# A change to a kernel

A Trainium2 kernel in raw Bass. Each change is traced through the code before it is run; then its result is given, and at the end why.

## The inputs

From the reference program:

~~~python
kernel_name = 'mk_decoder_postln_d2_seqx_r8_d26d7b'
~~~

The reference program's inputs, by name, type and shape:

~~~text
x: float32 [8, 256, 256]
ctx_2048: float32 [8, 64, 256]
L0_attn_in_proj_w: float32 [10272, 256]
L0_attn_conv_w: float32 [6144, 1, 4]
L0_attn_conv_b: float32 [6144]
L0_attn_dt_bias: float32 [32]
L0_attn_A_log: float32 [32]
L0_attn_D: float32 [32]
L0_attn_norm_w: float32 [4096]
L0_attn_out_proj_w: float32 [256, 4096]
L0_xattn_Wq: float32 [256, 256]
L0_xattn_bq: float32 [256]
L0_xattn_Wkv: float32 [256, 512]
L0_xattn_bkv: float32 [512]
L0_xattn_Wp: float32 [256, 256]
L0_xattn_bp: float32 [256]
L0_ffn_gate_w: float32 [704, 256]
L0_ffn_up_w: float32 [704, 256]
L0_ffn_down_w: float32 [256, 704]
L0_ffn_gate_s: float32 [704]
L0_ffn_up_s: float32 [704]
L0_ffn_down_s: float32 [256]
L1_attn_w_norm: float32 [256]
L1_attn_w_qkv: float32 [384, 256]
L1_attn_w_out: float32 [256, 256]
L1_xattn_Wq: float32 [256, 256]
L1_xattn_Wk: float32 [256, 256]
L1_xattn_Wv: float32 [256, 256]
L1_ffn_gate_w: float32 [64, 256]
L1_ffn_w_gate_up: float32 [64, 352, 256]
L1_ffn_w_down: float32 [64, 256, 176]
L1_ffn_ws_gate_up: float32 [704, 256]
L1_ffn_ws_down: float32 [256, 352]
~~~

## The kernel

This version passes the check below. Parts that the changes do not touch are left out, as marked.

~~~python
from contextlib import ExitStack
import numpy as np
import concourse.bass as bass
import concourse.mybir as mybir
F32 = mybir.dt.float32
BF16 = mybir.dt.bfloat16
ALU = mybir.AluOpType
ACT = mybir.ActivationFunctionType
AX = mybir.AxisListType
P = 128
E = 256
KE = E // P
B, S = 8, 256
T = B * S
NT = T // P
TPB = S // P
LN_EPS = 1e-5
LEAD = B + 1
H, HP, N, G, CK = 32, 128, 128, 8, 4
I = H * HP
HG = H // G
# ... lines 22 to 25 left out
GH = G // 2
NP = B // 2
class Resident:
    def __init__(self, nc, ctx):
        def sb(name, shape, dt):
            return ctx.enter_context(nc.sbuf_tensor(name, shape, dt))
        self.x = sb("x_rows", [P, NT, E], F32)
        self.xT = sb("x_cols", [P, KE, T], F32)
        self.ident = sb("ident", [P, P], F32)
        self.identb = sb("identb", [P, P], BF16)
        self.ones = sb("ones", [P, P], F32)
        self.norm_sems = [ctx.enter_context(nc.semaphore(f"norm_{name}"))
                          for name in ("varied", "rooted", "normed", "turned", "kept", "stored")]
        self.mhalf = sb("mhalf", [P, TPB * 32], F32)
        self.blank = sb("blank", [P, ROW], F32)
        self.tiles = nc.dram_tensor("moe_tiles", ((TILES + RING) * P, ROW), F32, kind="Internal").ap()
# ... lines 42 to 47 stand in the diff
        def _(pool):
            for one in sems:
                pool.sem_clear(one)
def forget(pool, r):
    for one in r.spent:
        pool.sem_clear(one)
    r.spent.clear()
def setup_stage(nc, a, r):
    with ExitStack() as ctx, ExitStack() as ctx2:
        loaded = ctx.enter_context(nc.semaphore("setup_loaded"))
# ... lines 58 to 61 left out
        def _(sp):
            sp.dma_start(r.xT[:], a["xT"].rearrange("(k p) t -> p k t", p=P)).then_inc(loaded, 16)
# ... lines 64 to 66 left out
        def _(pool):
            pool.memset(r.ident[:], 0.0)
            pool.memset(r.ones[:], 1.0)
# ... lines 70 to 83 left out
def mamba_stage(nc, a, r):
    with ExitStack() as ctx:
        def sb(name, shape, dt=F32):
            return ctx.enter_context(nc.sbuf_tensor(name, shape, dt))
        def sem(name):
            return ctx.enter_context(nc.semaphore(name))
        cum_rows = nc.dram_tensor("cum_rows", (H, T), F32, kind="Internal").ap()
        cb = sb("cb", [P, NP * GH, 2, TRI])
        dtc = sb("dtc", [P, NT, 2 * H])
        mamba_dt(nc, a, r, cum_rows, dtc)
        for half in range(2):
            mamba_bc(nc, a, r, half, cb)
            mamba_heads(nc, a, r, half, cum_rows, dtc, cb)
def mamba_dt(nc, a, r, cum_rows, dtc):
    with ExitStack() as ctx, ExitStack() as ctx2:
        ctx.callback(lambda: clear(nc, sems))
        def sb(name, shape, dt=F32):
            return ctx.enter_context(nc.sbuf_tensor(name, shape, dt))
        sems = []
        def sem(name):
            sems.append(ctx.enter_context(nc.semaphore(name)))
            return sems[-1]
# ... lines 106 to 111 left out
        ones = sb("dt_ones", [H, S])
        ps = [ctx.enter_context(nc.psum_tensor(f"ps_dt{i}", [P, 512], F32)) for i in range(4)]
        pt = [ctx.enter_context(nc.psum_tensor(f"ps_dtt{i}", [P, 8, 2 * H], F32)) for i in range(2)]
        loaded = sem("dt_loaded")
# ... lines 116 to 121 left out
        turned = sem("dt_turned")
# ... lines 123 to 132 left out
        def _(pe):
# ... lines 134 to 143 left out
            mm.then_inc(turned, 1)
# ... lines 145 to 153 left out
        def _(dve):
# ... lines 155 to 172 left out
            dve.wait_ge(turned, 1)
# ... lines 174 to 184 left out
class Pair:
    def __init__(self, g2, at):
        self.pg, self.q = divmod(at, B // 2)
        self.g2, self.g = g2, g2 * 2 + self.pg
        self.n, self.par = g2 * B + at, at % 2
def pair_turns(eng, slot, ahead):
    def turn(g2, at, last):
        g2, at = (g2, at) if at < B else (g2 + 1, at - B)
        return Pair(g2, at)
    def groups(g2, last):
        for at in range(B):
            slot([turn(g2, at + k, last) if not (last and at + k >= B) else None for k in range(ahead + 1)])
# ... lines 197 to 201 left out
def mamba_bc(nc, a, r, half, cb):
    with ExitStack() as ctx, ExitStack() as ctx2:
        ctx.callback(lambda: clear(nc, sems))
        def sb(name, shape, dt=F32):
            return ctx.enter_context(nc.sbuf_tensor(f"b{half}_{name}", shape, dt))
        sems = []
        def sem(name):
            sems.append(ctx.enter_context(nc.semaphore(f"b{half}_{name}")))
            return sems[-1]
# ... lines 211 to 219 left out
        loaded = [sem(f"bc_loaded{i}") for i in range(2)]
        masked = sem("bc_mask")
        projected = sem("bc_projected")
        tapped = sem("bc_tapped")
        convolved = sem("bc_convolved")
        silued = sem("bc_silued")
# ... lines 226 to 230 left out
        def loads(eng, s):
            if s.q == 0:
                eng.wait_ge(loaded[s.pg], (s.g2 + 1) * 32)
        @block.sync
        def _(sp):
            with sp.Fori(0, GH // 2) as g2:
                for pg in range(2):
                    sp.wait_ge(crossed, LEAD + (g2 * 2 + pg - 1) * (B // 2))
                    sp.dma_start(w[pg][:], a["w_bc"][half * GH + g2 * 2 + pg]).then_inc(loaded[pg], 16)
                    sp.dma_start(par[pg][:], a["bc_par"][half * GH + g2 * 2 + pg]).then_inc(loaded[pg], 16)
        @block.gpsimd
        def _(pool):
# ... lines 243 to 248 left out
            def slot(s):
                pool.wait_ge(kept, LEAD + s[0].n + 1)
                for u in range(2):
                    pool.tensor_tensor(rows(s[0], u), rows(s[0], u), mask[:], ALU.mult)
            pair_turns(pool, slot, 0)
        @block.tensor
        def _(pe):
            for sm in (projected, crossed):
                pe.drain().then_inc(sm, LEAD)
            def project(s):
                loads(pe, s)
                pe.wait_ge(convolved, LEAD + (s.n - 1) * BC)
                for c in range(BC):
# ... lines 262 to 264 left out
                    mm.then_inc(projected, 1)
            def cross(s):
                pe.wait_ge(silued, LEAD + (s.n + 1) * BC)
# ... lines 268 to 273 left out
            def slot(s):
                if s[2]:
                    project(s[2])
                if s[0]:
                    cross(s[0])
            pair_turns(pe, slot, AHEAD)
        @block.scalar
        def _(act):
            for sm in (tapped, silued, kept):
                act.drain().then_inc(sm, LEAD)
            def tap(s):
                loads(act, s)
                act.wait_ge(silued, LEAD + (s.n - 1) * BC)
                for c in range(BC):
                    act.wait_ge(projected, LEAD + s.n * BC + c + 1)
                    act.activation(pre[s.par][c][:], ps[s.par][c][:], ACT.Identity,
                                   bias=par[s.pg][:, c, CK:CK + 1], scale=par[s.pg][:, c, CK - 1:CK]).then_inc(tapped, 1)
            def silu(s):
                act.wait_ge(crossed, LEAD + s.n - 1)
                for c in range(BC):
                    act.wait_ge(convolved, LEAD + s.n * BC + c + 1)
                    act.activation(bc[s.par][c][:], pre[s.par][c][:], ACT.Silu).then_inc(silued, 1)
# ... lines 296 to 300 left out
            def slot(s):
                if s[2]:
                    tap(s[2])
                if s[0]:
                    keep(s[0])
                if s[1]:
                    silu(s[1])
            pair_turns(act, slot, AHEAD)
        @block.vector
        def _(dve):
            dve.drain().then_inc(convolved, LEAD)
            def slot(s):
                s = s[0]
                loads(dve, s)
                for c in range(BC):
                    dve.wait_ge(tapped, LEAD + s.n * BC + c + 1)
# ... lines 317 to 343 stand in the diff
        def sb(name, shape, dt=F32):
            return ctx.enter_context(nc.sbuf_tensor(f"h{half}_{name}", shape, dt))
        def psum(name, shape):
            return ctx.enter_context(nc.psum_tensor(f"h{half}_{name}", shape, F32))
        sems = []
        def sem(name):
            sems.append(ctx.enter_context(nc.semaphore(f"h{half}_{name}")))
            return sems[-1]
        XG = 2
        TW = 2 * TPB
        w_in = [sb(f"w{i}", [P, KE, HG, XG, HP], F32) for i in range(2)]
        w_out = [sb(f"wo{i}", [P, HG, E]) for i in range(2)]
        par = [sb(f"par{i}", [P, HG, NPAR]) for i in range(2)]
        dskip = [sb(f"d{i}", [P, HG]) for i in range(2)]
        cumb = [sb(f"cumb{i}", [P, HG, 2, S]) for i in range(2)]
        sel = [sb(f"sel{i}", [P, TW, 2, HG]) for i in range(2)]
        decay = [sb(f"decay{i}", [P, 2, TRI]) for i in range(HG)]
        pre = [sb(f"pre{i}", [P, 2, S]) for i in range(2)]
        xs = [sb(f"xs{i}", [P, 2 * S]) for i in range(HG)]
        gate = [sb(f"gate{i}", [P, 2 * S]) for i in range(HG)]
        halves = sb("halves", [P, HG])
        tz = [sb(f"tz{i}", [P, 2 * S]) for i in range(2)]
        tx = [sb(f"tx{i}", [P, 2 * S]) for i in range(2)]
# ... lines 367 to 374 stand in the diff
        pz = psum("pz", [P, 2 * S])
        pxt = psum("pxt", [P, TW, HP])
        py = psum("py", [P, 2, S])
        po = [psum(f"po{i}", [P, TPB, E]) for i in range(2)]
        pss = psum("pss", [P, 512])
        loaded = [sem(f"loaded{i}") for i in range(2)]
        cums = [sem(f"cums{i}") for i in range(2)]
        scaled = sem("wout_scaled")
        picked = sem("picked")
        argued = sem("argued")
        decayed = sem("decayed")
        projected = sem("projected")
        gprojected = sem("gprojected")
        tapped = sem("tapped")
        gated = sem("gated")
        opened = sem("opened")
        tanhed = sem("tanhed")
        convolved = sem("convolved")
        silued = sem("silued")
        turned = sem("turned")
        weighed = sem("weighed")
        matched = sem("matched")
# ... lines 397 to 628 stand in the diff
    with ExitStack() as ctx:
        def sb(name, shape, dt=F32):
            return ctx.enter_context(nc.sbuf_tensor(f"{tag}_{name}", shape, dt))
        stats = [sb(f"stats{i}", [P, U, 6]) for i in range(2)]
        mv = [sb(f"mv{i}", [P, U, 2]) for i in range(2)]
        rstd = [sb(f"rstd{i}", [P, U]) for i in range(2)]
        pt = [[ctx.enter_context(nc.psum_tensor(f"{tag}_pt{i}{k}", [P, U * P], F32)) for k in range(KE)] for i in range(2)]
        varied, rooted, normed, turned, kept, stored = r.norm_sems
        block = ctx.enter_context(nc.Block())
        TURNS = NT // U
        at = index * TURNS
        @block.vector
        def _(dve):
# ... lines 642 to 650 left out
            for t in range(TURNS):
                if t + 1 < TURNS:
                    moments(t + 1)
                dve.wait_ge(rooted, at + t + 1)
# ... lines 655 to 659 left out
        def _(pool):
            forget(pool, r)
            for t in range(TURNS):
                pool.wait_ge(varied, at + t + 1)
                pool.tensor_tensor(rstd[t % 2][:], mv[t % 2][:, :, 1], r.mhalf[:, 0:U], ALU.pow).then_inc(rooted, 1)
# ... lines 665 to 673 left out
        def _(pe):
            for t in range(TURNS):
# ... lines 676 to 680 left out
                mm.then_inc(turned, 1)
        @block.scalar
        def _(act):
            for t in range(TURNS):
                act.wait_ge(turned, at + t + 1)
# ... lines 686 to 688 left out
XH, XD = 16, E // 16
M = B * 64
KM = M // P
QS = 64
# ... lines 693 to 704 left out
        def sb(name, shape, dt=F32):
            return ctx.enter_context(nc.sbuf_tensor(name, shape, dt))
# ... lines 707 to 714 left out
def xattn0_context(nc, a, r, keysT, vals, wq, wp, bq, bp):
    with ExitStack() as ctx, ExitStack() as ctx2:
        ctx.callback(lambda: clear(nc, sems))
        def sb(name, shape, dt=F32):
            return ctx.enter_context(nc.sbuf_tensor("xc_" + name, shape, dt))
# ... lines 720 to 722 left out
        def sem(name):
            sems.append(ctx.enter_context(nc.semaphore("xc_" + name)))
            return sems[-1]
# ... lines 726 to 731 left out
        parts = sb("parts", [P, KM * XH, QS], BF16)
        ks = sb("ks", [P, KM * XH])
        kr = sb("kr", [P, KM * XH])
        vb = sb("vb", [P, KE, M])
# ... lines 736 to 741 left out
        loaded = sem("loaded")
        multiplied = sem("multiplied")
        split = sem("split")
        turned = sem("turned")
# ... lines 746 to 760 left out
        def _(pe):
# ... lines 762 to 772 left out
            for m in range(KM):
                for h2 in range(XH // 2):
                    at = m * XH + 2 * h2
                    mm = pe.transpose(pt[m][:, h2 * P:(h2 + 1) * P],
                                      parts[:, at:at + 2, :].rearrange("p a c -> p (a c)"), r.identb[:])
            mm.then_inc(turned, 1)
# ... lines 779 to 783 left out
            mm.then_inc(turned, 1)
        @block.vector
        def _(dve):
            dve.wait_ge(loaded, 9 * 16)
            dve.memset(parts[:], 0.0)
# ... lines 789 to 802 left out
            for part in range(3):
                dve.drain()
                dve.tensor_copy(parts[:, :, part * XD:(part + 1) * XD], resh)
                dve.drain()
                if part < 2:
                    dve.tensor_tensor(resh, resh, parts[:, :, part * XD:(part + 1) * XD], ALU.subtract)
            dve.nop().then_inc(split, 1)
            for f in range(KE):
                dve.tensor_scalar(vb[:, f, :], pv[f][:], bv[:, f:f + 1], None, ALU.add)
            dve.drain()
            dve.tensor_reduce(vs[:], vb[:], AX.X, ALU.max, apply_absolute_value=True)
            dve.drain()
            fake_quant_scales(dve, vs[:], vr[:], vs[:], 1.0 / 127, 1.0)
            for f in range(KE):
                dve.tensor_scalar(vb[:, f, :], vb[:, f, :], vr[:, f:f + 1], ROUND, ALU.mult, ALU.add)
                dve.tensor_scalar(wp[:, f, :], wp[:, f, :], vs[:, f:f + 1], None, ALU.mult)
            dve.drain()
            dve.tensor_scalar(vi[:], vb[:], ROUND, None, ALU.subtract).then_inc(split, 1)
            dve.wait_ge(turned, 1)
            for m in range(KM):
                ins = dve.tensor_copy(keysT[:, :, m * P:(m + 1) * P], pt[m][:].rearrange("p (h k) -> p h k", k=P))
# ... lines 824 to 832 stand in the diff
            return ctx.enter_context(nc.sbuf_tensor("xq_" + name, shape, dt))
        def psum(name, shape, dt=F32):
            return ctx.enter_context(nc.psum_tensor("xq_" + name, shape, dt))
        def sem(name):
            r.spent.append(ctx.enter_context(nc.semaphore("xq_" + name)))
            return r.spent[-1]
# ... lines 839 to 859 left out
        po = psum("po", [P, TPB, E])
# ... lines 861 to 875 left out
        scaled = sem("scaled")
        oturned = sem("oturned")
        okept = sem("okept")
        outed = sem("outed")
        added = sem("added")
# ... lines 881 to 916 left out
        def _(pe):
# ... lines 918 to 965 left out
            def oturn(s):
                pe.wait_ge(scaled, s + 1)
# ... lines 968 to 973 left out
            def out(s):
# ... lines 975 to 979 left out
                mm.then_inc(outed, 1)
# ... lines 981 to 1033 left out
        def _(dve):
# ... lines 1035 to 1064 left out
            def normalise(s):
# ... lines 1066 to 1069 left out
                dve.tensor_tensor(o[:].rearrange("p u (h d) -> p (u h) d", d=XD), po[:].rearrange("p u (h d) -> p (u h) d", d=XD),
                                  inv[:, :, None].to_broadcast([P, TH, XD]), ALU.mult).then_inc(scaled, 1)
            def add(s):
                dve.wait_ge(outed, s + 1)
                dve.wait_ge(based, s + 1)
                rows = r.x[:, s * TPB:(s + 1) * TPB, :]
                dve.tensor_tensor(rows, pt[:], rows, ALU.add).then_inc(added, 1)
# ... lines 1077 to 1090 left out
class Batch:
    def __init__(self, b, par):
        self.b, self.par = b, par
def batch_turns(eng, body):
    last = B - 1
# ... lines 1096 to 1102 left out
def ffn0_stage(nc, a, r):
    C = 512
    with ExitStack() as ctx:
        def sb(name, shape, dt=F32):
            return ctx.enter_context(nc.sbuf_tensor("fa_" + name, shape, dt))
        def psum(name, shape, dt=F32):
            return ctx.enter_context(nc.psum_tensor("f0_" + name, shape, dt))
        def sem(name):
            return ctx.enter_context(nc.semaphore("f0_" + name))
# ... lines 1112 to 1118 left out
        pg = [psum(f"pg{i}", [P, C]) for i in range(2)]
        pu = [psum(f"pu{i}", [P, C]) for i in range(2)]
        po = [psum(f"po{i}", [P, 512]) for i in range(2)]
        loaded = sem("loaded")
        scaled = sem("scaled")
        gated = sem("gated")
        silued = sem("silued")
        hidden = sem("hidden")
        outed = sem("outed")
        added = sem("added")
# ... lines 1129 to 1137 left out
        def _(pe):
            pe.drain().then_inc(outed, LEAD)
            pe.wait_ge(loaded, 80)
            with pe.Fori(0, T // C) as c:
                for f in range(FT):
# ... lines 1143 to 1147 left out
                    mm.then_inc(gated, 1)
                pe.wait_ge(hidden, LEAD + FT * c + FT)
                pe.wait_ge(scaled, 1)
                for t in range(C // P):
                    pe.wait_ge(added, LEAD + ((C // P) * c + t - 1 if t >= 2 else (C // P) * c))
# ... lines 1153 to 1165 left out
        def _(dve):
# ... lines 1167 to 1170 left out
            with dve.Fori(0, T // C) as c:
# ... lines 1172 to 1176 left out
                for t in range(C // P):
                    dve.wait_ge(outed, LEAD + (C // P) * c + t + 1)
                    row = r.x[:, bass.ds(c * (C // P) + t, 1), :].rearrange("p a e -> p (a e)")
                    dve.tensor_tensor(row, po[t % 2][:, 0:E], row, ALU.add).then_inc(added, 1)
AH, AKV = 32, 8
AD = E // AH
# ... lines 1183 to 1189 left out
        def sb(name, shape, dt=F32):
            return ctx.enter_context(nc.sbuf_tensor("a1_" + name, shape, dt))
# ... lines 1192 to 1198 left out
        def sb(name, shape, dt=F32):
            return ctx.enter_context(nc.sbuf_tensor("aw_" + name, shape, dt))
        def sem(name):
            return ctx.enter_context(nc.semaphore("aw_" + name))
# ... lines 1203 to 1206 left out
        loaded = sem("loaded")
# ... lines 1208 to 1248 left out
def attn1_tokens(nc, a, r, wqkv, wout, wscale):
    with ExitStack() as ctx:
        def sb(name, shape, dt=F32):
            return ctx.enter_context(nc.sbuf_tensor("at_" + name, shape, dt))
        def psum(name, shape, dt=F32):
            return ctx.enter_context(nc.psum_tensor("at_" + name, shape, dt))
        def sem(name):
            return ctx.enter_context(nc.semaphore("at_" + name))
        PARTS = 6
# ... lines 1258 to 1269 left out
        sqs = sb("sqs", [P, TPB, E])
# ... lines 1271 to 1298 left out
        po = psum("po", [P, 2, S])
        pu = psum("pu", [P, TPB * 2, 4, 32])
        loaded = sem("loaded")
        cleared = sem("cleared")
        squared = sem("squared")
        varied = sem("varied")
        rooted = sem("rooted")
# ... lines 1306 to 1308 left out
        projected = sem("projected")
# ... lines 1310 to 1329 left out
        outed = sem("outed")
        added = sem("added")
        block = ctx.enter_context(nc.Block())
        BANKS = [("q", 0, 0), ("q", 0, 1), ("q", 1, 0), ("q", 1, 1), ("k", 0, 0), ("k", 1, 0)]
        NB = len(BANKS)
        NQ = TPB * 2
        QORDER, QCOPIES = (0, 2, 4), ((1, 0), (3, 0), (5, 2))
        KORDER, KCOPIES = (0, 1, 3), ((2, 0), (4, 0), (5, 1))
# ... lines 1338 to 1359 left out
        def _(pool):
# ... lines 1361 to 1376 left out
            def root(s):
                pool.wait_ge(varied, s + 1)
                pool.tensor_tensor(rs[:], ss[:], r.mhalf[:, 0:TPB], ALU.pow).then_inc(rooted, 1)
# ... lines 1380 to 1395 left out
        def _(pe):
# ... lines 1397 to 1406 left out
            def project(s):
# ... lines 1408 to 1413 left out
            def pturn(s, n):
                kind, u, half = BANKS[n]
# ... lines 1416 to 1429 left out
            def score(s, d):
                u, head, ni = item(d)
# ... lines 1432 to 1445 left out
            def qturn(s, n):
                u, half = divmod(n, 2)
# ... lines 1448 to 1546 left out
        def _(act):
# ... lines 1548 to 1564 left out
            def pkeep(s, n):
                kind, u, half = BANKS[n]
# ... lines 1567 to 1570 left out
            def qkeep(s, n):
                u, half = divmod(n, 2)
# ... lines 1573 to 1610 left out
        def _(dve):
            dve.wait_ge(loaded, 48)
            dve.wait_ge(cleared, 2)
            def variance(s):
                dve.wait_ge(squared, s + 1)
                after(dve, rooted, s)
                dve.tensor_scalar(ss[:], ss[:], 1.0 / E, BIT_EPS, ALU.mult, ALU.add).then_inc(varied, 1)
# ... lines 1618 to 1649 left out
            def thirds(src, parts):
                for n, part in enumerate(parts):
                    wide = len(part.shape) > len(src.shape)
                    first = part[:, :, :, 0] if wide else part
# ... lines 1654 to 1659 left out
            def splits(s, kind):
                dve.drain()
                if kind == 1:
                    src = rot[:, :, AH:AH + AKV, :]
                    parts, order = [kp[:, :, :, :, AD * n:AD * (n + 1)] for n in range(PARTS)], KORDER
                    after(dve, pturned, s * NB)
                else:
                    src, parts, order = rot[:, :, 0:AH, :], [qp[s % 2][:, :, :, AD * n:AD * (n + 1)] for n in range(PARTS)], QORDER
                    after(dve, qturned, (s - 1) * NQ)
                thirds(src, [parts[at] for at in order]).then_inc(split, 1)
            def top(s, d):
                u, head, ni = item(d)
# ... lines 1672 to 1698 left out
            def add(s):
                dve.drain()
                dve.wait_ge(outed, s + 1)
                for u in range(TPB):
                    row = r.x[:, s * TPB + u, :]
                    ins = dve.scalar_tensor_tensor(out=row, in0=pab[1][:, u * E:(u + 1) * E], scalar=oamax[:, u:u + 1], in1=row,
                                                   op0=ALU.mult, op1=ALU.add)
                ins.then_inc(added, 1)
# ... lines 1707 to 1732 left out
BH, BD = 32, 8
# ... lines 1734 to 1739 left out
        def sb(name, shape, dt=F32):
            return ctx.enter_context(nc.sbuf_tensor("xs_" + name, shape, dt))
# ... lines 1742 to 1746 left out
def xattn1_context(nc, a, r, keysT, vals, wq):
    with ExitStack() as ctx:
        def sb(name, shape, dt=F32):
            return ctx.enter_context(nc.sbuf_tensor("xe_" + name, shape, dt))
        def sem(name):
            return ctx.enter_context(nc.semaphore("xe_" + name))
# ... lines 1753 to 1755 left out
        sq = sb("sq", [P, B, BH, BD])
# ... lines 1757 to 1762 left out
        loaded = sem("loaded")
        cleared = sem("cleared")
        projected = sem("projected")
        emptied = sem("emptied")
        squared = sem("squared")
        rooted = sem("rooted")
        padded = sem("padded")
        turned = sem("turned")
# ... lines 1771 to 1840 left out
def xattn1_queries(nc, a, r, keysT, vals, wq):
    with ExitStack() as ctx:
        def sb(name, shape, dt=F32):
            return ctx.enter_context(nc.sbuf_tensor("xr_" + name, shape, dt))
        def psum(name, shape, dt=F32):
            return ctx.enter_context(nc.psum_tensor("xr_" + name, shape, dt))
        def sem(name):
            return ctx.enter_context(nc.semaphore("xr_" + name))
# ... lines 1849 to 1852 left out
        sq = sb("sq", [P, TPB, E])
# ... lines 1854 to 1866 left out
        po = [psum(f"po{i}", [P, 2, S]) for i in range(2)]
# ... lines 1868 to 1871 left out
        squared = sem("squared")
        rooted = sem("rooted")
# ... lines 1874 to 1883 left out
        NI = PACKS
# ... lines 1885 to 1945 left out
            def slot(cur, nxt, m):
                for ahead, part in ((2, score), (0, mix)):
                    if m + ahead >= 0 and item(cur, nxt, m + ahead):
                        part(*item(cur, nxt, m + ahead))
            def body(prev, cur, nxt):
                for m in range(NI):
                    if nxt and m == QUERY:
                        query(nxt)
                    for n in range(NQ):
                        if nxt and m == TURNS[n]:
                            turn(nxt, n)
                    slot(cur, nxt, m)
                    if m == MTURN:
                        mturn(cur, 0)
                    if prev and m == MTURN2:
                        mturn(prev, 1)
# ... lines 1962 to 1988 left out
            def root(s):
                act.wait_ge(squared, LEAD + s.b + 1)
                act.activation(rs[:], ss[:], ACT.Sqrt).then_inc(rooted, 1)
# ... lines 1992 to 1998 left out
            def body(prev, cur, nxt):
                for m in range(NI):
                    if nxt and m == FETCH:
                        fetch(nxt)
                    for n in range(NQ):
                        if nxt and m == TURNS[n]:
                            keep(nxt, n)
                    if item(cur, nxt, m + 2):
                        exp(*item(cur, nxt, m + 2))
                    if nxt and m == ROOT:
                        root(nxt)
# ... lines 2010 to 2059 left out
            def body(prev, cur, nxt):
                if prev:
                    mkeep(prev, 1)
                if nxt:
                    square(nxt)
                if prev:
                    divide(prev)
                if nxt:
                    norm(nxt)
                mkeep(cur, 0)
# ... lines 2070 to 2076 left out
FE = 176
NE, TOPK = 64, 6
# ... lines 2079 to 2087 left out
def router_stage(nc, a, r, aug, chosen):
    C = 512
    U = C // P
    with ExitStack() as ctx:
        def sb(name, shape, dt=F32):
            return ctx.enter_context(nc.sbuf_tensor("ro_" + name, shape, dt))
        def sem(name):
            r.spent.append(ctx.enter_context(nc.semaphore("ro_" + name)))
            return r.spent[-1]
# ... lines 2097 to 2108 left out
        loaded = sem("loaded")
# ... lines 2110 to 2112 left out
        turned = sem("turned")
# ... lines 2114 to 2185 left out
        def sb(name, shape, dt=F32):
            return ctx.enter_context(nc.sbuf_tensor("moe_" + name, shape, dt))
# ... lines 2188 to 2200 left out
        def sb(name, shape, dt=F32):
            return ctx.enter_context(nc.sbuf_tensor("pl_" + name, shape, dt))
        def sem(name):
            r.spent.append(ctx.enter_context(nc.semaphore("pl_" + name)))
            return r.spent[-1]
        HT = NT // 2
        onesb = sb("onesb", [P, P], BF16)
        before = sb("before", [P, P], BF16)
        count = sb("count", [P, NT + 1, NE])
        tiles = sb("tiles", [P, NE])
        upto = sb("upto", [P, NE])
        first = sb("first", [P, NE])
        ones = sb("ones", [P, NE])
# ... lines 2214 to 2299 left out
def experts_stage(nc, a, r, aug, slots, ends, rounds, expert, held):
    C = 512
    U = C // P
    NB = 3
    with ExitStack() as ctx:
        def sb(name, shape, dt=F32):
            return ctx.enter_context(nc.sbuf_tensor("ex_" + name, shape, dt))
        def psum(name, shape, dt=F32):
            return ctx.enter_context(nc.psum_tensor("ex_" + name, shape, dt))
        def sem(name):
            return ctx.enter_context(nc.semaphore("ex_" + name))
# ... lines 2311 to 2319 left out
        xT = [sb(f"xT{i}", [P, KE, P]) for i in range(2)]
        gate = [sb(f"gate{i}", [P, FE]) for i in range(2)]
# ... lines 2322 to 2325 left out
        pg = [psum(f"pg{i}", [P, C]) for i in range(NB)]
        ph = [psum(f"ph{i}", [P, C]) for i in range(NB)]
        po = [psum(f"po{i}", [P, 512]) for i in range(2)]
# ... lines 2329 to 2338 left out
        loaded = [sem(f"loaded{i}") for i in range(2)]
# ... lines 2340 to 2344 left out
        gated = sem("gated")
        silued = sem("silued")
# ... lines 2347 to 2349 left out
        outed = sem("outed")
        weighed = sem("weighed")
        summed = [sem(f"summed{i}") for i in range(2)]
        released = sem("released")
        finished = sem("finished")
# ... lines 2355 to 2402 left out
            def body(past, g, i):
                pool.wait_ge(weighed, LEAD + g * RING + i + 1)
                if not isinstance(g, int) or i >= 2:
                    pool.wait_ge(summed[i % 2], (g * PER + i // 2) * 16)
                pool.sem_inc(released)
                pool.indirect_dma_start(out=r.sums[i % 2][:, :], out_offset=bass.IndirectOffsetOnAxis(ap=sidx[i][:, 0:1], axis=0),
                                        in_=y[i % 2][:], in_offset=None, compute_op=ALU.add).then_inc(summed[i % 2], 16)
# ... lines 2410 to 2463 left out
            def body(past, g, i):
                j = g * RING + i
                gateup(g, i)
                if not isinstance(g, int) or i >= 1:
                    hturn(j - 1, (i + 1) % 2)
                if not isinstance(g, int) or i >= 2:
                    down(j - 2, i % 2)
                xturn(g + (i + 2) // RING, (i + 2) % RING)
# ... lines 2472 to 2506 left out
            def body(past, g, i):
                j = g * RING + i
                silu(j, i % 2)
                if not isinstance(g, int) or i >= 1:
                    hkeep(j - 1, (i + 1) % 2)
                xkeep(g + (i + 2) // RING, (i + 2) % RING)
                act.wait_ge(noted, j + 1)
                fetch(g + 1, i)
# ... lines 2515 to 2554 left out
            def body(past, g, i):
                j = g * RING + i
                note(past, g, i)
                hide(j, i % 2)
                if not isinstance(g, int) or i >= 2:
                    weigh(j - 2, i % 2, (i + 2) % RING)
# ... lines 2561 to 2586 left out
    gate, wx, wb, wc, wdt = np.split(w, [I, 2 * I, 2 * I + G * N, 2 * I + 2 * G * N])
# ... lines 2588 to 2590 left out
    conv = np.concatenate([i["L0_attn_conv_w"][:, 0, :], i["L0_attn_conv_b"][:, None],
                           padded(i["L0_attn_norm_w"], (I + 2 * G * N,))[:, None]], 1)
# ... lines 2593 to 2635 left out
~~~

## The check

Each version is built for the chip and then run in the instruction-level simulator with its race detector on. The run must end, and the outputs must be finite and agree with the reference within bounds. A version can fail by a data race, a semaphore race, a deadlock, NaN or inf, wrong values, a read of memory that it has not written, or a refusal by the build. The simulator fills memory that was never written with NaN and refuses most reads of bytes that still belong to an earlier tile. The race detector takes semaphore waits and drains, with what follows from them, as order. Queue order serves between TensorE's matmuls and transposes, except in the row-tile case below; on another engine it does not order a compute instruction's write after an earlier compute instruction's read, whatever the distance. It also counts as data races, when nothing orders them, two engines on one PSUM bank and 32-partition quadrant, reads included; two matmuls from different row tiles of one tiling mode into one bank and quadrant; and two Pool instructions in which different Q7 cores both read or both write the same 16 partitions, the cores being counted from each operand's start partition. A wait on an engine's compute instruction covers its earlier compute instructions. Most reads of SBUF or PSUM bytes last written under another tensor's name are refused, padding included.

## Change 1, to the kernel above

~~~diff
--- before.py
+++ after.py
@@ -42,6 +42,9 @@
         self.sums = [nc.dram_tensor(f"moe_sums{i}", (T + P, E), F32, kind="Internal").ap() for i in range(2)]
         self.blanked = ctx.enter_context(nc.semaphore("blanked"))
         self.spent = []
+def after(eng, sem, count):
+    if count > 0:
+        eng.wait_ge(sem, count)
 def clear(nc, sems):
     with nc.Block() as block:
         @block.gpsimd
@@ -317,27 +320,17 @@
                     conv_taps(dve, pre[s.par][c], ps[s.par][c], par[s.pg][:, c, :], 0, None).then_inc(convolved, 1)
             pair_turns(dve, slot, 0)
 class Step:
-    def __init__(self, g2, pg, two, vb):
-        self.g2, self.pg, self.vb, self.two = g2, pg, vb, two
-        self.g = g2 * 2 + pg
-        self.p = two * 2 + vb
-        self.n = self.g * NP + self.p
-        self.opens = isinstance(two, int) and self.p == 0
-def head_turns(eng, body, group=None):
-    def groups(g2, last):
-        for pg in range(2):
-            if group:
-                group(g2, pg)
-            before = Step(g2, 0, NP // 2 - 1, 1) if pg else Step(g2 - 1, 1, NP // 2 - 1, 1)
-            after = Step(g2, 1, 0, 0) if pg == 0 else (None if last else Step(g2 + 1, 0, 0, 0))
-            body(before, Step(g2, pg, 0, 0), Step(g2, pg, 0, 1))
-            with eng.Fori(0, NP // 2 - 1) as i:
-                body(Step(g2, pg, i, 0), Step(g2, pg, i, 1), Step(g2, pg, i + 1, 0))
-                body(Step(g2, pg, i, 1), Step(g2, pg, i + 1, 0), Step(g2, pg, i + 1, 1))
-            body(Step(g2, pg, NP // 2 - 1, 0), Step(g2, pg, NP // 2 - 1, 1), after)
-    with eng.Fori(0, GH // 2 - 1) as g2:
-        groups(g2, False)
-    groups(GH // 2 - 1, True)
+    def __init__(self, n):
+        self.n = n
+        self.g, self.p = divmod(n, NP)
+        self.g2, self.pg = divmod(self.g, 2)
+        self.two, self.vb = divmod(self.p, 2)
+STEPS = [Step(n) for n in range(GH * NP)]
+def head_slots(first, last, body):
+    for k in range(first, len(STEPS) * HG + last):
+        body(k)
+def at_head(h):
+    return (STEPS[h // HG], h % HG, h) if 0 <= h < len(STEPS) * HG else None
 def mamba_heads(nc, a, r, half, cum_rows, dtc, cb):
     with ExitStack() as ctx, ExitStack() as ctx2:
         ctx.callback(lambda: clear(nc, sems))
@@ -367,8 +360,9 @@
         xt = [sb(f"xt{i}", [P, TW, HP]) for i in range(2)]
         mix = [sb(f"mix{i}", [P, 2, TRI]) for i in range(2)]
         y = sb("y", [P, 2 * S])
-        hh = [sb(f"h{i}", [P, 2 * S]) for i in range(2)]
+        hh = [sb(f"h{i}", [P, 2 * S]) for i in range(HG)]
         sq = [sb(f"sq{i}", [P, 2 * S]) for i in range(2)]
+        sqs = [sb(f"sqs{i}", [P, 2 * S]) for i in range(2)]
         var = sb("var", [P, TW])
         rstd = sb("rstd", [P, TW])
         px = [psum(f"px{i}", [P, 2, S]) for i in range(2)]
@@ -397,232 +391,214 @@
         scanned = sem("scanned")
         finished = sem("finished")
         squared = sem("squared")
+        totalled = sem("totalled")
+        pooled = sem("pooled")
         outed = sem("outed")
         vared = sem("vared")
         rooted = sem("rooted")
         added = sem("added")
         block = ctx2.enter_context(nc.Block())
-        def head(cur, nxt, j):
-            step, j = (cur, j) if j < HG else (nxt, j - HG)
-            return (step, j, step.n * HG + j) if step and j >= 0 else None
-        def slot(parts, cur, nxt, j):
+        def slot(parts, k):
             for ahead, part in parts:
-                at = head(cur, nxt, j + ahead)
-                if at:
-                    part(*at)
+                if at_head(k + ahead):
+                    part(*at_head(k + ahead))
         @block.sync
         def _(sp):
-            def group(g2, pg):
-                sp.wait_ge(added, LEAD + (g2 * 2 + pg - 1) * NP)
-                g = (g2 * 2 + pg) * 2 + half
+            def group(s):
+                pg = s.pg
+                after(sp, added, (s.g - 1) * NP)
+                g = s.g * 2 + half
                 sp.dma_start(w_in[pg][:], a["w_xg"][g]).then_inc(loaded[pg], 16)
                 sp.dma_start(w_out[pg][:], a["w_out"][g]).then_inc(loaded[pg], 16)
                 sp.dma_start(par[pg][:], a["h_par"][g]).then_inc(loaded[pg], 16)
                 sp.dma_start(dskip[pg][:], a["d_skip"][g].partition_broadcast(P)).then_inc(loaded[pg], 16)
             def cum(s):
-                sp.wait_ge(argued, LEAD + (s.n - 1) * HG)
+                after(sp, argued, (s.n - 1) * HG)
                 sp.dma_start(cumb[s.vb][:].rearrange("p j u l -> p j (u l)"),
                              cum_rows[bass.ds((s.g * 2 + half) * HG, HG), bass.ds(s.p * 2 * S, 2 * S)].partition_broadcast(P)).then_inc(cums[s.vb], 16)
-            with sp.Fori(0, GH // 2) as g2:
-                for pg in range(2):
-                    group(g2, pg)
-                    with sp.Fori(0, NP // 2) as two:
-                        for vb in range(2):
-                            cum(Step(g2, pg, two, vb))
-            sp.wait_ge(added, LEAD + GH * NP)
+            for s in STEPS:
+                if s.p == 0:
+                    group(s)
+                cum(s)
+            sp.wait_ge(added, len(STEPS))
         @block.gpsimd
         def _(pool):
-            for one in (scaled, matched, argued):
-                pool.drain().then_inc(one, LEAD)
             pool.memset(halves[:], 0.5)
             pool.drain()
-            pool.drain().then_inc(rooted, LEAD - 1)
-            def group(g2, pg):
-                pool.wait_ge(loaded[pg], (g2 + 1) * 64)
+            def group(s):
+                pg = s.pg
+                pool.wait_ge(loaded[pg], (s.g2 + 1) * 64)
                 pool.tensor_tensor(dskip[pg][:], dskip[pg][:], halves[:], ALU.mult)
                 pool.tensor_tensor(w_out[pg][:], w_out[pg][:], par[pg][:, :, CK + 1:CK + 2].to_broadcast([P, HG, E]),
                                    ALU.mult).then_inc(scaled, 1)
             def argue(s, j, h):
                 pool.wait_ge(cums[s.vb], (s.g * (NP // 2) + s.two + 1) * 16)
-                pool.wait_ge(picked, LEAD + s.n + 1)
+                pool.wait_ge(picked, s.n + 1)
                 for u in range(2):
+                    if u == 1 and j == 0 and s.n >= 2:
+                        root(STEPS[s.n - 2])
                     pool.tensor_scalar(decay[j][:, u, 0:S], cumb[s.vb][:, j, u, :], sel[s.vb][:, u * TPB, 1, j:j + 1], 0.0,
                                        ALU.subtract, ALU.min)
                     ins = pool.tensor_scalar(decay[j][:, u, S:TRI], cumb[s.vb][:, j, u, P:S], sel[s.vb][:, u * TPB + 1, 1, j:j + 1], 0.0,
                                              ALU.subtract, ALU.min)
                 ins.then_inc(argued, 1)
             def match(s, j, h):
-                pool.wait_ge(scanned, LEAD + h - 1)
-                pool.wait_ge(decayed, LEAD + h + 1)
+                after(pool, scanned, h - 1)
+                pool.wait_ge(decayed, h + 1)
                 cbj = cb[:, bass.ds(s.p * GH + j, 1), :, :].rearrange("p a u l -> p (a u) l")
                 pool.tensor_tensor(mix[j % 2][:], decay[j][:], cbj, ALU.mult).then_inc(matched, 1)
             def root(s):
-                pool.wait_ge(vared, LEAD + s.n + 1)
-                pool.wait_ge(added, LEAD + s.n)
+                pool.wait_ge(vared, s.n + 1)
+                after(pool, added, s.n)
                 pool.tensor_tensor(rstd[:], var[:], r.mhalf[:, 0:TW], ALU.pow).then_inc(rooted, 1)
             parts = ((2, match), (3, argue))
-            def body(prev, cur, nxt):
-                for j in range(HG):
-                    if j == 0:
-                        root(prev)
-                    slot(parts, cur, nxt, j)
-            for j in range(-3, 0):
-                slot(parts, Step(0, 0, 0, 0), None, j)
-            head_turns(pool, body, group)
-            root(Step(GH // 2 - 1, 1, NP // 2 - 1, 1))
+            def body(k):
+                if k % (HG * NP) == 0 and k < len(STEPS) * HG:
+                    group(STEPS[k // HG])
+                slot(parts, k)
+            head_slots(-3, 0, body)
+            root(STEPS[-2])
+            root(STEPS[-1])
         @block.tensor
         def _(pe):
-            for one in (projected, gprojected, turned, scanned, outed):
-                pe.drain().then_inc(one, LEAD)
             def project(s, j, h):
-                if s.opens and j == 0:
+                if s.p == 0 and j == 0:
                     pe.wait_ge(loaded[s.pg], (s.g2 + 1) * 64)
-                pe.wait_ge(convolved, LEAD + h - 1)
+                after(pe, convolved, h - 1)
                 for k in range(KE):
                     mm = pe.matmul(px[j % 2][:].rearrange("p u l -> p (u l)"), w_in[s.pg][:, k, j, 0, :],
-                                   r.xT[:, k, bass.ds(s.p * 2 * S, 2 * S)], start=(k == 0), stop=(k == KE - 1))
+                                   r.xT[:, k, s.p * 2 * S:(s.p + 1) * 2 * S], start=(k == 0), stop=(k == KE - 1))
                 mm.then_inc(projected, 1)
-                pe.wait_ge(opened, LEAD + h)
+                after(pe, opened, h)
                 for k in range(KE):
-                    mm = pe.matmul(pz[:], w_in[s.pg][:, k, j, 1, :], r.xT[:, k, bass.ds(s.p * 2 * S, 2 * S)],
+                    mm = pe.matmul(pz[:], w_in[s.pg][:, k, j, 1, :], r.xT[:, k, s.p * 2 * S:(s.p + 1) * 2 * S],
                                    start=(k == 0), stop=(k == KE - 1))
                 mm.then_inc(gprojected, 1)
             def scan(s, j, h):
-                pe.wait_ge(weighed, LEAD + h + 1)
-                pe.wait_ge(matched, LEAD + h + 1)
-                pe.wait_ge(finished, LEAD + h)
+                pe.wait_ge(weighed, h + 1)
+                pe.wait_ge(matched, h + 1)
+                after(pe, finished, h)
                 for u in range(2):
                     pe.matmul(py[:, u, :], xt[j % 2][:, u * TPB, :], mix[j % 2][:, u, 0:S], start=True, stop=False)
                     mm = pe.matmul(py[:, u, P:S], xt[j % 2][:, u * TPB + 1, :], mix[j % 2][:, u, S:TRI], start=False, stop=True)
                 mm.then_inc(scanned, 1)
             def turn(s, j, h):
-                pe.wait_ge(silued, LEAD + h + 1)
-                pe.wait_ge(weighed, LEAD + h)
+                pe.wait_ge(silued, h + 1)
+                after(pe, weighed, h)
                 for t in range(TW):
                     mm = pe.transpose(pxt[:, t, :], xs[j][:, t * P:(t + 1) * P], r.ident[:])
                 mm.then_inc(turned, 1)
             def out(s, j, h):
-                pe.wait_ge(finished, LEAD + h + 1)
-                pe.wait_ge(squared, LEAD + h + 1)
+                pe.wait_ge(finished, h + 1)
                 if j == 0:
-                    pe.wait_ge(added, LEAD + s.n)
-                    pe.wait_ge(scaled, LEAD + s.g + 1)
+                    after(pe, added, s.n)
+                    pe.wait_ge(scaled, s.g + 1)
                 for t in range(TW):
-                    pe.matmul(po[t // TPB][:, t % TPB, :], hh[j % 2][:, t * P:(t + 1) * P], w_out[s.pg][:, j, :],
-                              start=(j == 0 and t % TPB == 0), stop=(j == HG - 1), skip_group_check=True)
-                    mm = pe.matmul(pss[:, t:t + 1], sq[j % 2][:, t * P:(t + 1) * P], r.ones[:, 0:1],
-                                   start=(j == 0 and t == 0), stop=(j == HG - 1), skip_group_check=True)
+                    mm = pe.matmul(po[t // TPB][:, t % TPB, :], hh[j][:, t * P:(t + 1) * P], w_out[s.pg][:, j, :],
+                                   start=(j == 0 and t % TPB == 0), stop=(j == HG - 1), skip_group_check=True)
                 mm.then_inc(outed, 1)
-            parts = ((3, project), (1, scan), (2, turn), (0, out))
-            def body(prev, cur, nxt):
-                for j in range(HG):
-                    slot(parts, cur, nxt, j)
-            for j in range(-3, 0):
-                slot(parts, Step(0, 0, 0, 0), None, j)
-            head_turns(pe, body)
+                if j == HG - 1:
+                    pe.wait_ge(totalled, (s.n + 1) * (HG - 1))
+                    after(pe, vared, s.n)
+                    for t in range(TW):
+                        mm = pe.matmul(pss[:, t:t + 1], sqs[s.vb][:, t * P:(t + 1) * P], r.ones[:, 0:1], start=True, stop=True)
+                    mm.then_inc(pooled, 1)
+            parts = ((3, project), (1, scan), (2, turn), (-1, out))
+            head_slots(-3, 1, lambda k: slot(parts, k))
         @block.scalar
         def _(act):
-            for one in (decayed, gated, tapped, tanhed, squared, weighed):
-                act.drain().then_inc(one, LEAD)
             def decays(s, j, h):
-                act.wait_ge(argued, LEAD + h + 1)
+                act.wait_ge(argued, h + 1)
                 act.activation(decay[j][:], decay[j][:], ACT.Exp).then_inc(decayed, 1)
             def square(s, j, h):
-                act.wait_ge(finished, LEAD + h + 1)
-                act.wait_ge(outed, LEAD + h - 1)
-                act.activation(sq[j % 2][:], hh[j % 2][:], ACT.Square).then_inc(squared, 1)
+                act.wait_ge(finished, h + 1)
+                if j == 0:
+                    after(act, pooled, s.n - 1)
+                    act.activation(sqs[s.vb][:], hh[j][:], ACT.Square).then_inc(squared, 1)
+                else:
+                    after(act, totalled, s.n * (HG - 1) + (0, 0, -1, 1)[j])
+                    act.activation(sq[j % 2][:], hh[j][:], ACT.Square).then_inc(squared, 1)
             def activate(s, j, h):
-                if s.opens and j == 0:
+                if s.p == 0 and j == 0:
                     act.wait_ge(loaded[s.pg], (s.g2 + 1) * 64)
-                act.wait_ge(projected, LEAD + h + 1)
-                act.wait_ge(silued, LEAD + h - 1)
+                act.wait_ge(projected, h + 1)
+                after(act, silued, h - 1)
                 act.activation(pre[j % 2][:], px[j % 2][:], ACT.Identity,
                                bias=par[s.pg][:, j, CK:CK + 1], scale=par[s.pg][:, j, CK - 1:CK]).then_inc(tapped, 1)
-                act.wait_ge(gprojected, LEAD + h + 1)
-                act.wait_ge(opened, LEAD + h - 1)
+                act.wait_ge(gprojected, h + 1)
+                after(act, opened, h - 1)
                 act.activation(tz[j % 2][:], pz[:], ACT.Tanh, scale=0.5).then_inc(gated, 1)
             def weigh(s, j, h):
-                act.wait_ge(scanned, LEAD + h - 1)
-                act.wait_ge(turned, LEAD + h + 1)
+                after(act, scanned, h - 1)
+                act.wait_ge(turned, h + 1)
                 for t in range(TW):
                     ins = act.activation(xt[j % 2][:, t, :], pxt[:, t, :], ACT.Copy, scale=sel[s.vb][:, t, 0, j:j + 1])
                 ins.then_inc(weighed, 1)
             def tanh(s, j, h):
-                act.wait_ge(convolved, LEAD + h + 1)
+                act.wait_ge(convolved, h + 1)
                 act.activation(tx[j % 2][:], pre[j % 2][:].rearrange("p u l -> p (u l)"), ACT.Tanh, scale=0.5).then_inc(tanhed, 1)
             parts = ((2, decays), (0, square), (3, activate), (2, weigh), (3, tanh))
-            def body(prev, cur, nxt):
-                for j in range(HG):
-                    slot(parts, cur, nxt, j)
-            for j in range(-3, 0):
-                slot(parts, Step(0, 0, 0, 0), None, j)
-            head_turns(act, body)
+            head_slots(-3, 0, lambda k: slot(parts, k))
         @block.vector
         def _(dve):
-            for one in po:
-                dve.memset(one[:], 0.0)
-            dve.memset(pss[:, 0:TW], 0.0)
-            for one in (picked, convolved, opened, silued, finished):
-                dve.drain().then_inc(one, LEAD)
-            dve.drain().then_inc(vared, LEAD - 1)
-            dve.drain().then_inc(added, LEAD - 1)
             def select(s):
                 for t in range(TW):
                     ins = dve.tensor_copy(sel[s.vb][:, t, :, :],
-                                          dtc[:, bass.ds(s.p * TW + t, 1), :].rearrange("p a (c h) -> p (a c) h", c=2)[:, :, bass.ds((s.g * 2 + half) * HG, HG)])
+                                          dtc[:, s.p * TW + t, :].rearrange("p (c h) -> p c h", c=2)[:, :, (s.g * 2 + half) * HG:(s.g * 2 + half + 1) * HG])
                 ins.then_inc(picked, 1)
             def conv(s, j, h):
-                if s.opens and j == 0:
+                if s.p == 0 and j == 0:
                     dve.wait_ge(loaded[s.pg], (s.g2 + 1) * 64)
-                dve.wait_ge(tapped, LEAD + h + 1)
+                dve.wait_ge(tapped, h + 1)
                 conv_taps(dve, pre[j % 2], px[j % 2], par[s.pg][:, j, :], 0, None).then_inc(convolved, 1)
             def open_(s, j, h):
-                dve.wait_ge(gated, LEAD + h + 1)
+                dve.wait_ge(gated, h + 1)
                 dve.scalar_tensor_tensor(out=gate[j][:], in0=tz[j % 2][:], scalar=1.0, in1=pz[:],
                                          op0=ALU.add, op1=ALU.mult).then_inc(opened, 1)
             def silu(s, j, h):
-                dve.wait_ge(tanhed, LEAD + h + 1)
+                dve.wait_ge(tanhed, h + 1)
                 dve.scalar_tensor_tensor(out=xs[j][:], in0=tx[j % 2][:], scalar=1.0, in1=pre[j % 2][:].rearrange("p u l -> p (u l)"),
                                          op0=ALU.add, op1=ALU.mult).then_inc(silued, 1)
             def finish(s, j, h):
                 if j == 0:
-                    dve.wait_ge(scaled, LEAD + s.g + 1)
-                dve.wait_ge(scanned, LEAD + h + 1)
+                    dve.wait_ge(scaled, s.g + 1)
+                dve.wait_ge(scanned, h + 1)
                 dve.scalar_tensor_tensor(out=y[:], in0=xs[j][:], scalar=dskip[s.pg][:, j:j + 1], in1=py[:].rearrange("p u l -> p (u l)"),
                                          op0=ALU.mult, op1=ALU.add)
                 dve.drain()
-                dve.wait_ge(outed, LEAD + h - 1)
-                dve.tensor_tensor(hh[j % 2][:], y[:], gate[j][:], ALU.mult).then_inc(finished, 1)
+                after(dve, outed, h - HG + 1)
+                dve.tensor_tensor(hh[j][:], y[:], gate[j][:], ALU.mult).then_inc(finished, 1)
+            def total(s, j, h):
+                if j:
+                    dve.wait_ge(squared, h + 1)
+                    dve.tensor_tensor(sqs[s.vb][:], sqs[s.vb][:], sq[j % 2][:], ALU.add).then_inc(totalled, 1)
             def variance(s):
-                dve.wait_ge(outed, LEAD + (s.n + 1) * HG)
-                dve.wait_ge(rooted, LEAD + s.n)
+                dve.wait_ge(pooled, s.n + 1)
+                after(dve, rooted, s.n)
                 dve.tensor_scalar(var[:], pss[:, 0:TW], 1.0 / GS, 4 * MAMBA_EPS, ALU.mult, ALU.add).then_inc(vared, 1)
             def add(s):
-                dve.wait_ge(rooted, LEAD + s.n + 1)
+                dve.wait_ge(rooted, s.n + 1)
                 for t in range(TW):
-                    row = r.x[:, bass.ds(s.p * TW + t, 1), :].rearrange("p a e -> p (a e)")
+                    row = r.x[:, s.p * TW + t, :]
                     ins = dve.scalar_tensor_tensor(out=row, in0=po[t // TPB][:, t % TPB, :], scalar=rstd[:, t:t + 1], in1=row,
                                                    op0=ALU.mult, op1=ALU.add)
                 ins.then_inc(added, 1)
-            def body(prev, cur, nxt):
-                for j in range(HG):
-                    finish(*head(cur, nxt, j))
-                    if j == 0:
-                        variance(prev)
-                    slot(((2, silu),), cur, nxt, j)
-                    if j == 0:
-                        if nxt:
-                            select(nxt)
-                        add(prev)
-                    slot(((3, conv), (3, open_)), cur, nxt, j)
-            first = Step(0, 0, 0, 0)
-            select(first)
-            for j in range(-3, 0):
-                slot(((2, silu), (3, conv), (3, open_)), first, None, j)
-            head_turns(dve, body)
-            last = Step(GH // 2 - 1, 1, NP // 2 - 1, 1)
-            variance(last)
-            add(last)
+            def body(k):
+                n, j = divmod(k, HG)
+                if n == len(STEPS):
+                    dve.drain()
+                slot(((0, finish), (-1, total), (2, silu)), k)
+                if j == 0 and n + 1 < len(STEPS):
+                    select(STEPS[n + 1])
+                if j == 1 and n >= 1:
+                    variance(STEPS[n - 1])
+                slot(((3, conv), (3, open_)), k)
+                if j == 1 and n >= 1:
+                    add(STEPS[n - 1])
+            select(STEPS[0])
+            head_slots(-3, 1, body)
+            variance(STEPS[-1])
+            add(STEPS[-1])
 def norm_stage(nc, a, r, index, out=None):
     tag = f"norm{index}"
     U = 4
@@ -824,9 +800,6 @@
             ins.then_inc(freed, 1)
             dve.wait_ge(turned, 2)
             dve.tensor_copy(vals[:].rearrange("p m e -> p (m e)"), pt[0][:])
-def after(eng, sem, count):
-    if count > 0:
-        eng.wait_ge(sem, count)
 def xattn0_queries(nc, a, r, keysT, vals, wq, wp, bq, bp):
     with ExitStack() as ctx:
         def sb(name, shape, dt=F32):
~~~

### Trace

1. Hunks in order.
 - `after` moves above `clear` with the same body; its old copy goes.
 - `Step(n)`, `STEPS`, `head_slots` and `at_head` replace the register loops. With GH = 4, NP = 4, HG = 4 there are 16 steps and 64 heads.
 - Buffers: `hh` goes from 2 to 4, and `sqs[2]` is new, each [P, 512] fp32.
 - New semaphores are `totalled` and `pooled`; every LEAD pre-increment in the stage goes.
 - SP and Pool: plain counts; `root(n-2)` sits inside `argue` of step n.
 - PE: `out` moves to ahead -1 and loses its wait on `squared`; `pss` gets one single-shot set of matmuls per step.
 - ACT: `square` writes `sqs` for j=0, `sq` otherwise.
 - DVE: memsets of `po` and `pss` go; `total` is new; `variance` and `add` run at j==1 of the next step.

2. Space. TRI is S+P = 384 by the slice `S:TRI` matched with `P:S`. Bytes per partition in heads: w_in 16384, w_out 8192, cumb 16384, sel 256, decay 12288, pre 4096, xs 8192, gate 8192, tz 4096, tx 4096, xt 4096, mix 6144, y 2048, hh 8192, sq 4096, sqs 4096, about 300 of small ones: about 111100. `cb` is 49152, `dtc` 4096, the resident tensors 34304 plus `blank`. That gives about 198700 plus `blank`, whose ROW is left out. The Trainium skill's SBUF page gives about 208 KiB usable (212992). A row near E words leaves over 12 KiB. PSUM: px 2, pz, pxt, py, po 2, pss = 8 banks, unchanged.

3. Removed memsets: is never-written PSUM read? `start=(j == 0 and t % TPB == 0)` fires on the first matmul of each `po` bank. The PSUM page says such a matmul clears the whole bank's bits on its quadrants, so t=1, with start False, overwrites. j=1..3 accumulate. `pss[:, t:t+1]` now has start and stop both True in each column; a later start clears bits but not data, and nothing accumulates there. `variance` reads only `pss[:, 0:TW]`, all four written. The old memsets fed an add for a step before the first; `n >= 1` removes that read.

4. Is `sq` reused safely? `after(act, totalled, s.n * (HG - 1) + (0, 0, -1, 1)[j])`. For n=5: j=1 needs 15, so total of step 4 j=3 has read `sq[1]`. j=2 needs 14, total of step 4 j=2, the last reader of `sq[0]`. j=3 needs 16, total of step 5 j=1. All exact. For n=0, j=2 gives -1, no wait, first use.

5. Is `sqs` safe? ACT j=0 of step n waits `pooled` >= n-1, so the pooling matmuls of step n-2 have finished; those waited `totalled` (n-1)*3. PE reads after `(s.n + 1) * (HG - 1)`. `total` for j=1 waits `squared` h+1, which covers ACT's earlier j=0 write. `total` reads `sqs` that DVE itself wrote one head earlier: the Vector page says a same-engine read after write needs a wait or drain. Body k runs `finish(k)`, containing `dve.drain()`, before `total(k-1)`; so a drain stands between every two totals. At k=64 there is no finish, but `if n == len(STEPS): dve.drain()` stands before `total(63)`. Closed.

6. `out` no longer waits for `squared`: can DVE overwrite `hh[j]` while ACT still squares it? `finish(h)` waits `outed` >= h-3, covering out(h-4). For the ACT reader: if head h-4 has j≠0, `total(h-4)` on DVE in body h-3 waited `squared` h-3. If j=0, `total(h-3)` in body h-2 waited `squared` h-2, which covers it. Both precede finish(h). Closed.

7. Other DVE reuse. `y` in finish(h) after its read in finish(h-1): `scanned` h+1 implies scan(h), which waited `finished` h. `gate[j]` in open(h), body h-3: finish(h-3) waited scan(h-3), which waited `finished` h-3, so finish(h-4) is done. `select(n+1)` overwrites `sel` of step n-1 in body 4n, after finish(4n) waited `scanned` 4n+1; through `weighed` and `matched` that covers weigh(4n-1), and through `decayed` and `argued` argue(4n-1). `var` is guarded by `rooted` n, `rstd` by `added` n. For `r.x` rows, steps with the same p are four apart, with drains between.

8. Pool reuse. argue(h) rewrites `decay[j]` last read by match(h-4). In the same body match(h-1) came first and waited `scanned` >= h-2; scan(h-4) waited `matched` h-3. Closed. `mix` waits `scanned` h-1.

9. PSUM engines. `po`: out(4n) waits `added` n, after add(n-1) read it. `pss`: `after(pe, vared, s.n)` follows variance(n-1). `px`, `pz`, `pxt` and `py` keep `convolved` h-1, `opened` h, `weighed` h and `finished` h. No bank is left unordered.

10. Deadlock, middle trip, body 4n. PE: project(4n+3), scan(4n+1), turn(4n+2), out(4n-1), then pooling, which waits `totalled` 3n. DVE gives that in `total(4n-1)`, second in its body 4n, needing ACT square(4n-1) from body 4n-1. scan(4n+1) needs finish(4n), first on DVE. silu(4n+2) needs tanh(4n+2) from ACT body 4n-1. conv(4n+3) needs project(4n+3), first on PE. No cycle.

11. Body 4n+1. DVE: finish(4n+1), silu(4n+3), `variance(n-1)` on `pooled` n (PE body 4n), conv and open of 4n+4, then `add(n-1)` on `rooted` n. Pool body 4n+1: match(4n+3) needs `scanned` 4n+2 from PE body 4n and `decayed` 4n+4 from the head of ACT's body; argue(4n+4) needs `picked` n+2, selected in DVE body 4n; between its halves comes root(n-1) on `vared` n, available. PE out(4n), last in its body, waits `added` n. Of PE's body, DVE's conv(4n+4) needs only project(4n+4), first on PE. The chain ends.

12. Ends. Body -3: select(0) precedes all; project(0), activate(0), conv(0), argue(0) follow in turn. k=-3 gives divmod (-1, 1), so neither variance nor add runs. Roots 0 to 13 come from steps 2 to 15, 14 and 15 after the loop. Body 61: add(14) needs root(14); Pool's last match(63) needs scan(61) of PE body 60, so Pool reaches it. PE k=64 runs out(63) and pools at `totalled` 48; variance(15), root(15), add(15) finish, and SP's `added` 16 is met.

13. Loads. Group 2 overwrites `w_in[0]`, `par[0]`, `dskip[0]` and `w_out[0]` after `added` 4, behind out(15), pooling and all DVE readers of group 0; ACT's reads precede `tapped`. SP reaches it after cum(7), which needs `argued` 24, from Pool body 20; project(32) needs it at body 29. `cumb[vb]` waits `argued` (n-1)*4, exact. Pool scales group 1 at k=16 before finish(16) needs `scaled` 2. Each semaphore has one incrementing engine or ordered DMA rounds.

14. Operands and values. `dtc` rearranged to [P, 2, H] and sliced by 4 matches `sel[:, t]`, [P, 2, 4]. `total` is SBUF on DVE. Summing four squares before the ones product gives the same statistic with fp32 regrouping.

15. Weighing. No fault was found. The riskiest access is the in-place `total` on `sqs`, closed by the drain in `finish` and the explicit one at k=64; next is `hh` without PE's wait on `squared`, closed by `dve.wait_ge(squared, h + 1)` in `total`. The residue is the left-out ROW. The forecast is a pass.

Verdict before the run: it passes the check (chance of passing: 88 in 100).

### Result

The version passed the check. It also gave the right result on a Trainium2 chip.

## Why change 1 passed

A near version failed with a data race:

~~~text
RaceCondition: Single-core race (core 0)
READ(h0_sqs1) without proper synchronization with prior op WRITE(h0_sqs1) which is DVE instruction #751, but this READ is only synchronized with DVE instructions through #750.
Prior Instruction I-5804 : DVE TensorTensor wait:S[h0_squared]>=63 out=[dt.float32@h0_sqs1_set:[[512, 128], [1, 512]]] in=[dt.float32@h0_sqs1_set:[[512, 128], [1, 512]], dt.float32@h0_sq0_set:[[512, 128], [1, 512]]] op=AluOpType.add  update:S[h0_totalled]++1
[cut]
~~~

From that version to this one:

~~~diff
--- before.py
+++ after.py
@@ -586,4 +586,6 @@
             def body(k):
                 n, j = divmod(k, HG)
+                if n == len(STEPS):
+                    dve.drain()
                 slot(((0, finish), (-1, total), (2, silu)), k)
                 if j == 0 and n + 1 < len(STEPS):
~~~

The riskiest spot is `sqs`. DVE's `total` reads and rewrites `sqs[s.vb]` in place once per head with j of 1, 2 or 3. In body k, `finish(k)` runs before `total(k-1)`, and its `dve.drain()` stands between two successive totals. At k = 64 there is no head 64, so no `finish` runs. The lines `if n == len(STEPS):` and `dve.drain()` supply the missing drain.

The near version lacked just those two lines. Its prior instruction waits on `h0_squared` >= 63 and adds `h0_sq0` into `h0_sqs1`, so it is `total(62)` (step 15, j = 2), issued in body 63. The read is ordered only through DVE #750, one short of #751. The message is cut, so the reader is likely `total(63)`. Its wait for `squared` 64 follows ACT, and nothing there follows `total(62)`. PE's pooling waits for `totalled` 48, which covers every total.

The deciding rule comes from the check and the message: queue order on DVE does not order a read after an earlier write; a wait or drain does. The Vector page likewise says a same-engine read after write is not safe by itself. What the near version does on a chip is not run.

The trace in hindsight. Step 5 decided it: it placed a drain between every two totals and named the k = 64 exception that the near version's message then showed.

One attribution in step 5 is false: "the Vector page says a same-engine read after write needs a wait or drain". That page lists a semaphore, one intervening DVE op, or forced strict ordering as removing the hazard; that an explicit drain counts as order comes from the check. The finding stands.

Step 2 rested on the left-out `ROW` and inferred `TRI` from slices; the pass settles that the build accepts the space. Recounted, the `sq`, `hh`, deadlock and end-of-loop values of steps 4, 6, 10, 11 and 12 hold.

To carry over. When a DVE tile is accumulated in place and the drain between two accumulations comes from another part of the loop body, check the trips at the loop's end, where that part is skipped but the accumulation still runs.
